# A change to a kernel

A Trainium2 kernel in raw Bass. Each change is traced through the code before it is run; then its result is given, and at the end why.

## The inputs

The reference program's inputs, by name, type and shape:

~~~text
L0_attn_x: float32 [8, 1024, 128]
L0_attn_Qw: float32 [128, 128]
L0_attn_Kw: float32 [128, 128]
L0_attn_Vw: float32 [128, 128]
L0_ffn_Wg: float32 [16, 128]
L0_ffn_bias_corr: float32 [16]
L0_ffn_W1: float32 [16, 64, 128]
L0_ffn_W2: float32 [16, 128, 64]
L0_ffn_Ws1: float32 [128, 128]
L0_ffn_Ws2: float32 [128, 128]
~~~

## The kernel

This version passes the check below. Parts that the changes do not touch are left out, as marked.

~~~python
import itertools
from contextlib import ExitStack
import concourse.bass as bass
from concourse import mybir
F32 = mybir.dt.float32
F32R = mybir.dt.float32r
BF16 = mybir.dt.bfloat16
I32 = mybir.dt.int32
ALU = mybir.AluOpType
ACT = mybir.ActivationFunctionType
AX = mybir.AxisListType
P = 128
# ... lines 13 to 22 left out
class FfnSems:
    def __init__(self, sem, tag):
        self.stat = sem(tag + "stat")
        self.var_done = sem(tag + "var_done")
        self.rstd_done = sem(tag + "rstd_done")
        self.shift_done = sem(tag + "shift_done")
# ... lines 29 to 35 left out
        self.sig_done = sem(tag + "sig_done")
# ... lines 37 to 44 left out
        self.wT_done = sem(tag + "wT_done")
# ... lines 46 to 54 left out
        self.res_done = sem(tag + "res_done")
class AttentionSems:
    def __init__(self, sem):
# ... lines 58 to 63 stand in the diff
        self.zlo_done = sem("a_zlo_done")
        self.q_done = sem("a_q_done")
        self.qhi_done = sem("a_qhi_done")
        self.qlo_done = sem("a_qlo_done")
# ... lines 68 to 79 stand in the diff
    E, I, _ = W1.shape
    NT = B * S // P
    TG = 4
    GT = TG * P
    NG = NT // TG
    F = E * I + Ws1.shape[0]
    NCH = F // P
    NC = E * I // P
    QT = S // P
    EG = E // N_GRP
    UN = 2
    AHEAD = 4
    HB = 3
    RING = 6
# ... lines 94 to 99 stand in the diff
    out_v = out.rearrange("b (t p) d -> p (b t) d", p=P)
    scratch = nc.dram_tensor("scratch", [2, NG, E, GT], F32, kind="Internal").ap()
    with ExitStack() as ctx:
        def sb(name, shape, dt=F32):
            return ctx.enter_context(nc.sbuf_tensor(name, shape, dt))
        def sem(name):
            return ctx.enter_context(nc.semaphore(name))
        x_sb = sb("x_sb", [P, NT + PADT, D])
        w_raw = sb("w_raw", [P, 2 * NCH * P])
# ... lines 109 to 122 left out
        vw = sb("vw", [P, D])
        bias_bc = sb("bias_bc", [P, E])
        ident = sb("ident", [P, P])
# ... lines 126 to 134 left out
        rstd, wroot = roots[:, 0:TG], roots[:, TG:2 * TG]
# ... lines 136 to 141 stand in the diff
        x_hi = sb("x_hi", [P, UN, GT], F32R)
        x_lo = sb("x_lo", [P, UN, GT], F32R)
# ... lines 144 to 159 left out
        wb = sb("wb", [P, UN, NC, GT])
        s_sb = sb("s_sb", [P, RING, GT])
        shared = sb("shared", [P, PR * S])
        shared_r = sb("shared_r", [P, 2 * RING * GT], F32R)
# ... lines 164 to 166 left out
        oT = sb("oT", [P, GT])
        zn = sb("zn", [P, UN, QT, D])
# ... lines 169 to 171 left out
        q_lo = [x_lo[:].rearrange("p u n -> p (u n)"), shared_r[:, S:2 * S]]
        nmax = sb("nmax", [P, UN, QT])
        rsum = sb("rsum", [P, UN, QT])
# ... lines 175 to 183 stand in the diff
        tr_ps = psum[:, 5, :]
        lg_ps = psum[:, 6, 0:P]
# ... lines 186 to 192 stand in the diff
                ends = itertools.accumulate((TG * E,) * 5 + (TG * N_GRP,) * 2 + (E, 2 * TG, TG))
                cut = [home[:, a:b] for a, b in itertools.pairwise((0, *ends))]
# ... lines 195 to 199 left out
                self.bias = cut[7]
# ... lines 201 to 207 stand in the diff
        x_in = [sem(f"x_in{g}") for g in range(4)]
# ... lines 209 to 215 left out
        FF = [FfnSems(sem, "f0_"), FfnSems(sem, "f1_")]
        AT = AttentionSems(sem)
        def wait(eng, s, value):
            if not (isinstance(value, int) and value <= 0):
                eng.wait_ge(s, value)
        def nothing(step):
# ... lines 222 to 224 left out
        def _(sp):
# ... lines 226 to 232 left out
            for g in range(2, 4):
                sp.dma_start(x_sb[:, TG * g:TG * (g + 1), :], x_v[:, TG * g:TG * (g + 1), :]).then_inc(x_in[g], 16)
            sp.dma_start(x_sb[:, 4 * TG:NT, :], x_v[:, 4 * TG:NT, :]).then_inc(x_rest, 16)
            sp.dma_start(qk_raw[:, 0, :], Qw).then_inc(small_in, 16)
            sp.dma_start(qk_raw[:, 1, :], Kw).then_inc(small_in, 16)
# ... lines 238 to 253 stand in the diff
                        cs = slice(half * NC // 2, (half + 1) * NC // 2)
                        for e in range(P // I):
                            src = scratch[phase, bass.ds(n, 1)].rearrange("n (c e) t -> (n e) c t", e=P // I)[e:e + 1, cs, :]
                            sp.dma_start(wb[e * I:(e + 1) * I, u, cs], src.broadcast_to([I, NC // 2, GT])).then_inc(F.w_loaded[u][half], 16)
# ... lines 258 to 276 stand in the diff
        def _(pool):
            nc.gpsimd.memset(ident[:], 0.0).then_inc(self_done, 1)
# ... lines 279 to 285 left out
            nc.gpsimd.memset(x_sb[:, NT:NT + PADT, :], 0.0).then_inc(const_done, 1)
            def inv_std(S_, n, var, out_, readers):
                pool.wait_ge(S_.var_done, n + 1)
                for r, count in readers:
                    wait(pool, r, count)
# ... lines 291 to 296 stand in the diff
                    wait(pool, F.scw_done, g)
                    nc.gpsimd.tensor_tensor(wroot, wsum, neg_half[:, 0:TG], ALU.pow).then_inc(F.norm_done, 1)
# ... lines 299 to 304 left out
                def x_lo_part(g, u):
                    pool.wait_ge(F.xhi_done, g + 1)
                    nc.gpsimd.tensor_tensor(x_lo[:, u, :], x_f[:, u, :], x_hi[:, u, :].bitcast(F32),
                                            ALU.subtract).then_inc(F.xlo_done, 1)
                def inv(n):
                    inv_std(F, n, var, rstd, [(F.xn_done, n), (F.xn2_done, n)])
                def inv_and_norm_root(g):
# ... lines 312 to 316 left out
                    nc.gpsimd.tensor_tensor(roots[:], powers[:], neg_half[:, 0:2 * TG], ALU.pow).then_inc(F.rstd_done, 1)
                def start():
                    inv(0)
                    inv(1)
                    if F is FF[0]:
# ... lines 322 to 338 stand in the diff
                            j = u * NCH + c
                            if c == 1 and not last:
                                inv_and_norm_root(g)
                            if c == 6 and not last:
# ... lines 343 to 358 stand in the diff
            copy = lambda o, i, scale=1.0: nc.scalar.activation(o, i, ACT.Copy, scale=scale)
            sc.dma_start(w2_raw[:, 0:NC, :].rearrange("h c (j i) -> h (c j) i", i=I),
                         W2.rearrange("e h i -> h e i")).then_inc(w2_in, 16)
            sc.dma_start(w2_raw[:, NC, :], Ws2).then_inc(w2_in, 16)
            sc.wait_ge(const_done, 1)
            nc.scalar.activation(warm[:], neg_half[:], ACT.Sigmoid)
            def normalise(F, g, t):
                if t == 0:
                    sc.wait_ge(F.shift_done, g + 1)
                    wait(sc, F.xnT_done, g)
                ins = nc.scalar.activation(xn[:, t, :], x_sb[:, bass.ds(g * TG + t, 1), :].rearrange("p t d -> p (t d)"),
                                           ACT.Identity, bias=shift[:, t:t + 1], scale=rstd[:, t:t + 1])
                if t == TG // 2 - 1:
                    ins.then_inc(F.xn_done, 1)
                if t == TG - 1:
                    ins.then_inc(F.xn2_done, 1)
            def ffn(F, phase):
# ... lines 376 to 391 left out
                def wT_copy(g, src):
                    sc.wait_ge(F.scwT_done, g + 1)
                    wait(sc, F.w_stored, 16 * g)
                    copy(wT[:], src[0:E * TG, 0:P]).then_inc(F.wT_done, 1)
# ... lines 396 to 435 left out
                def start(k):
                    for n in range(PREP):
                        if k == (1, 3, 9, 16)[n]:
                            first_half(n)
                        if k == (2, 4, 10, 17)[n]:
                            x_copy(n, n % UN, tr_ps)
                        if n < 3 and k == (3, 5, 11)[n]:
                            sigmoid(n, n % UN, tr_ps, by_exp=True)
# ... lines 444 to 450 stand in the diff
                    for u in range(UN):
# ... lines 452 to 470 left out
                def run(first_extra, last_extra):
# ... lines 472 to 478 left out
            def attention(close_ffn, start_ffn, lead_ffn):
                A = AT
                def z_hi_copy(b, u, half, src):
                    sc.wait_ge(A.t_done, 2 * b + half + 1)
                    copy(z_hi[:, u, half * 512:half * 512 + 512], src).then_inc(A.zhi_done, 1)
                def q_hi_copy(b, u, half, src):
# ... lines 485 to 557 stand in the diff
                flat = lambda a, k: a[:, 4 * k:4 * k + 4, :].rearrange("p c n -> p (c n)")
                if w < 2:
                    copy(flat(w1_hi, w), src).then_inc(wt_hi, 1)
# ... lines 561 to 569 left out
            def attention_matrix():
                copy(identb[:], ident[:]).then_inc(m_copied, 1)
                sc.wait_ge(m_done, 1)
                copy(m_f[:], o_ps[1][:, 0:P], scale=float(D) ** -0.5).then_inc(m_copied, 1)
                sc.wait_ge(m_copied, 2)
                copy(m_hi[:], m_f[:]).then_inc(m_hi_done, 1)
            sc.wait_ge(const_done, 4)
# ... lines 577 to 586 stand in the diff
            tt = nc.vector.tensor_tensor
            f32 = lambda ap: ap.bitcast(F32)
            v.wait_ge(const_done, 4)
            nc.vector.memset(cand[:, :, E:E + 4], ABSENT).then_inc(FF[0].stat, 1)
            nc.vector.memset(scw[:, E:, :], 0.0).then_inc(FF[0].stat, 1)
            n_const = 2
            v.wait_ge(FF[0].stat, n_const)
            def weights_lo(w):
                v.wait_ge(wt_hi, w + 1)
                src = wt_ps[w]
# ... lines 597 to 609 left out
            def norm_mean(S_, n, bn_, mv_, tiles, base):
                v.wait_ge(S_.stat, base + n * (2 * tiles) + tiles)
                carry(0)
                for t in range(tiles):
                    nc.vector.bn_aggr(mv_[:, t, :], bn_[:, t, :]).then_inc(S_.stat, 1)
            def norm_eps(S_, n, mv_, tiles, base, out_):
                v.wait_ge(S_.stat, base + (n + 1) * (2 * tiles))
                nc.vector.tensor_scalar(out_, mv_[:, 0:tiles, 1], LN_EPS, None, ALU.add).then_inc(S_.var_done, 1)
            def ffn(F, phase):
# ... lines 619 to 621 left out
                def home(g, beyond):
                    return on_sb if phase == 1 and isinstance(g, int) and g <= beyond else on_ps
# ... lines 624 to 631 left out
                def stats(g, tiles):
                    norm_stats(F, bn, g * TG, tiles)
                def mean(g):
                    wait(v, F.shift_done, g)
                    norm_mean(F, g, bn, home(g, PREP).mv, TG, base)
                    norm_eps(F, g, home(g, PREP).mv, TG, base, var)
                def normalise(g, t):
                    v.wait_ge(F.shift_done, g + 1)
                    wait(v, F.xnT_done, g)
                    ins = nc.vector.tensor_scalar(xn[:, t, :], x_sb[:, bass.ds(g * TG + t, 1), :].rearrange("p t d -> p (t d)"),
                                                  rstd[:, t:t + 1], shift[:, t:t + 1], ALU.mult, ALU.add)
                    if t == TG - 1:
                        ins.then_inc(F.xn2_done, 1)
# ... lines 645 to 652 stand in the diff
                    def after(k):
# ... lines 654 to 869 left out
            def attention(close_ffn, start_ffn, lead_ffn):
                A = AT
                def z_lo_part(b, u, half, src):
                    v.wait_ge(A.zhi_done, 2 * b + half + 1)
                    cs = slice(half * 512, half * 512 + 512)
                    tt(z_lo[:, u, cs], src, f32(z_hi[:, u, cs]), ALU.subtract).then_inc(A.zlo_done, 1)
                def q_lo_part(b, u, half, src):
                    v.wait_ge(A.qhi_done, 2 * b + half + 1)
                    cs = slice(half * 512, half * 512 + 512)
                    tt(q_lo[u][:, cs], src, f32(q_hi[u][:, cs]), ALU.subtract).then_inc(A.qlo_done, 1)
                def row_max(b, t, u):
# ... lines 881 to 908 stand in the diff
                        stats(0, 0)
                    if k == 1:
                        stats(0, 1)
# ... lines 912 to 973 stand in the diff
            opening0()
            begin_attention, run_attention, end_attention = attention(close0, start1, lead1)
            run0(nothing, begin_attention)
# ... lines 977 to 980 left out
        def _(pe):
            mm = nc.tensor.matmul
# ... lines 983 to 986 left out
            def weights_transpose(w):
                dst = wt_ps[w]
# ... lines 989 to 1004 left out
            def ffn(F, phase):
# ... lines 1006 to 1018 left out
                def w_transpose(g, dst, sigmoids=0):
                    pe.wait_ge(F.scw_done, g + 1)
                    wait(pe, F.sig_done, sigmoids)
                    wait(pe, F.wT_done, g)
                    nc.tensor.transpose(dst[:, 0:P], scw[:].rearrange("p e t -> p (e t)"), ident[:]).then_inc(F.scwT_done, 1)
# ... lines 1024 to 1046 left out
                def opening():
# ... lines 1048 to 1072 left out
                    w_transpose(1, wT_ps, sigmoids=3)
                    pe.wait_ge(m_copied, 2)
                    lead(AHEAD - 1)
# ... lines 1076 to 1082 stand in the diff
                    if k == 12:
# ... lines 1084 to 1090 stand in the diff
                    for u in range(UN):
                        g = i * UN + u
                        for c in range(NCH):
# ... lines 1094 to 1105 left out
                            if c == 7 and not last:
                                wait(pe, F.xf_done, g + PREP)
                                wait(pe, F.res_done, g)
                                xn_transpose(g + PREP, tr_ps)
# ... lines 1110 to 1117 stand in the diff
                    body(NG // UN - 1, False, True, last_extra)
                def close():
                    o_transpose(NG - 1, NG + 2)
                return opening, start, lead, run, close
# ... lines 1122 to 1131 stand in the diff
                    cs = slice(half * 512, half * 512 + 512)
                    split3(dst, m_hi[:], m_lo[:], z_hi[:, u, cs], z_lo[:, u, cs]).then_inc(A.q_done, 1)
                def score(b, t, u):
                    if t % HQ == 0:
                        pe.wait_ge(A.qlo_done, 2 * b + t // HQ + 1)
                    wait(pe, A.exp_done, QT * b + t - 1)
                    dst = sc_ps[t % 2]
                    w = (t + 1) * P
                    qs = slice(t * P, (t + 1) * P)
                    for c0 in range(0, w, 512):
                        c1 = min(c0 + 512, w)
# ... lines 1143 to 1246 stand in the diff
            opening0()
            begin_attention, run_attention, end_attention = attention(close0, start1, lead1)
# ... lines 1249 to 1270 left out
~~~

## The check

Each version is built for the chip and then run in the instruction-level simulator with its race detector on. The run must end, and the outputs must be finite and agree with the reference within bounds. A version can fail by a data race, a semaphore race, a deadlock, NaN or inf, wrong values, a read of memory that it has not written, or a refusal by the build. The simulator fills memory that was never written with NaN and refuses most reads of bytes that still belong to an earlier tile. The race detector takes semaphore waits and drains, with what follows from them, as order. Queue order serves between TensorE's matmuls and transposes, except in the row-tile case below; on another engine it does not order a compute instruction's write after an earlier compute instruction's read, whatever the distance. It also counts as data races, when nothing orders them, two engines on one PSUM bank and 32-partition quadrant, reads included; two matmuls from different row tiles of one tiling mode into one bank and quadrant; and two Pool instructions in which different Q7 cores both read or both write the same 16 partitions, the cores being counted from each operand's start partition. A wait on an engine's compute instruction covers its earlier compute instructions. Most reads of SBUF or PSUM bytes last written under another tensor's name are refused, padding included.

## Change 1, to the kernel above

~~~diff
--- before.py
+++ after.py
@@ -58,6 +58,7 @@
         self.stat = sem("a_stat")
         self.var_done = sem("a_var_done")
         self.rstd_done = sem("a_rstd_done")
+        self.shift_done = sem("a_shift_done")
         self.zn_done = sem("a_zn_done")
         self.t_done = sem("a_t_done")
         self.zhi_done = sem("a_zhi_done")
@@ -68,12 +69,13 @@
         self.sc_done = sem("a_sc_done")
         self.max_done = sem("a_max_done")
         self.exp_done = sem("a_exp_done")
-        self.tp_done = sem("a_tp_done")
-        self.pT_done = sem("a_pT_done")
-        self.u_done = sem("a_u_done")
+        self.blocks_done = sem("a_blocks_done")
+        self.moved = [sem(f"a_moved{r}") for r in range(4)]
+        self.mixed = sem("a_mixed")
         self.uT_done = sem("a_uT_done")
         self.out_done = sem("a_out_done")
         self.rinv_done = sem("a_rinv_done")
+        self.scaled = sem("a_scaled")
         self.fin_done = sem("a_fin_done")
 def macaron_kernel(nc, x, Qw, Kw, Vw, Wg, bias_corr, W1, W2, Ws1, Ws2, out):
     B, S, D = x.shape
@@ -94,6 +96,10 @@
     WHOLE = (5,)
     PREP = 4
     PR = 4
+    ZHOME = (0, 2, 1, 0, 2, 1, 0, 1)
+    Q = 32
+    NQ = P // Q
+    MOVES = NQ * NQ * 16
     PADT = 3 * TG
     assert D == P and Ws1.shape[0] == P and NCH * UN % RING == 0 and NCH * UN % HB == 0 and NG % UN == 0 and PADT >= QT >= 2 * TG
     x_v = x.rearrange("b (t p) d -> p (b t) d", p=P)
@@ -136,6 +142,7 @@
         a_bn = sb("a_bn", [P, QT, 6])
         a_mv = sb("a_mv", [P, QT, 2])
         a_rstd = sb("a_rstd", [P, QT])
+        a_shift = sb("a_shift", [P, QT])
         shift = sb("shift", [P, TG])
         xn = sb("xn", [P, TG, D])
         x_f = sb("x_f", [P, UN, GT])
@@ -175,9 +182,24 @@
         rinv = sb("rinv", [P, 2, QT // 2])
         prob = shared[:].rearrange("p (r n) -> p r n", r=PR)
         HQ = QT // 2
-        pT = [w_raw[:, 0:HQ * HQ * P].rearrange("p (k q) -> p k q", k=HQ),
-              wb[:, 1].rearrange("p c n -> p (c n)")[:, 0:QT * HQ * P].rearrange("p (k q) -> p k q", k=QT)]
-        uT = s_sb[:, AHEAD:AHEAD + 2, :]
+        HP = QT // 2
+        keys = [2 * r + 2 for r in range(HP)]
+        size = [NQ * n * 2 * Q for n in keys]
+        late = sb("late", [P, size[2]])
+        s_flat = s_sb[:].rearrange("p r n -> p (r n)")
+        wb_flat = wb[:, 1].rearrange("p c n -> p (c n)")
+        r_tail = shared_r[:, 2 * S:2 * S + size[0] + size[1]].bitcast(F32)
+        sent = [s_flat[:, 0:size[0]], s_flat[:, size[0]:size[0] + size[1]], late[:], wb_flat[:, 0:size[3]]]
+        got = [r_tail[:, 0:size[0]], r_tail[:, size[0]:], wb_flat[:, size[3]:size[3] + size[2]], w_raw[:, 0:size[3]]]
+        sent = [ap.rearrange("p (j x) -> p j x", j=NQ) for ap in sent]
+        got = [ap.rearrange("p (i x) -> p i x", i=NQ) for ap in got]
+        z_homes = [zn[:, 0], zn[:, 1], x_f[:].rearrange("p u (t d) -> p (u t) d", d=D)]
+        def z_home(b):
+            return z_homes[ZHOME[b]]
+        def uT(b, half):
+            if half == 0:
+                return wb_flat[:, size[3] + size[2]:size[3] + size[2] + GT]
+            return late[:, 0:GT] if b == B - 1 else s_sb[:, RING - 1, :]
         psum = ctx.enter_context(nc.psum_tensor("psum", [P, 8, 512], F32))
         up_ps = [psum[:, b, :] for b in range(HB)]
         o_ps = [psum[:, 3, :], psum[:, 4, :]]
@@ -186,7 +208,6 @@
         wT_ps = psum[:, 6, P:2 * P]
         v_ps = psum[:, 7, :]
         sc_ps = [psum[:, 0:2, :].rearrange("p a n -> p (a n)"), psum[:, 2:4, :].rearrange("p a n -> p (a n)")]
-        tp_ps = psum[:, 4:6, :].rearrange("p a n -> p (a n)")
         misc_ps = psum[:, 6, :]
         class RouteTiles:
             def __init__(self, home):
@@ -201,7 +222,7 @@
                 self.mv = per_tile(cut[8])
                 self.wsum = cut[9]
         on_sb, on_ps = RouteTiles(rt_sb[:]), RouteTiles(v_ps)
-        q_ps, z_ps = psum[:, 1, :], psum[:, 3, :]
+        half_ps = psum[:, 4, :]
         u_ps = psum[:, 7, :]
         wt_ps = [psum[:, b, :] for b in (0, 1, 3, 4, 2)]
         N_SETS = len(wt_ps)
@@ -238,16 +259,19 @@
             sp.dma_start(vw[:], Vw).then_inc(small_in, 16)
             def ffn(phase):
                 F = FF[phase]
-                def spread(n, u):
+                def keep(n):
                     sp.wait_ge(F.wT_done, n + 1)
                     row = scratch[phase, bass.ds(n, 1)].rearrange("n e (t p) -> (n e t) p", p=P)
                     sp.dma_start(row, wT[:]).then_inc(F.w_stored, 16)
+                def spread(n, u):
                     sp.wait_ge(F.w_stored, 16 * (n + 1))
                     if phase == 1 and isinstance(n, int) and n < UN:
                         if n == 0:
                             sp.wait_ge(FF[0].s_done, NG * NCH)
                         else:
-                            sp.wait_ge(AT.u_done, 2 * B)
+                            sp.wait_ge(AT.mixed, HP * B - 1)
+                            sp.wait_ge(AT.moved[HP - 1], MOVES * B)
+                            sp.wait_ge(AT.out_done, 2 * B - 1)
                     if not (isinstance(n, int) and n < 2):
                         sp.wait_ge(F.s_done, NCH * (n - 2) + NC)
                     for half in range(2):
@@ -258,19 +282,40 @@
                 def store(g):
                     sp.wait_ge(F.res_done, g + 1)
                     sp.dma_start(out_v[:, bass.ds(g * TG, TG), :], x_sb[:, bass.ds(g * TG, TG), :]).then_inc(stored, 16)
-                for n in range(2 * UN):
+                if phase == 1:
+                    last = B - 1
+                    move(last, 0)
+                    move(last, 1)
+                    keep(0)
+                    move(last, 2)
+                    spread(0, 0)
+                    move(last, 3)
+                    keep(1)
+                    spread(1, 1)
+                for n in range(0 if phase == 0 else UN, 2 * UN):
+                    keep(n)
                     spread(n, n % UN)
                     if phase == 1 and n == 2 * UN - 1:
                         store(n - 3)
                 with sp.Fori(2, NG // UN) as i:
                     for u in range(UN):
+                        keep(i * UN + u)
                         spread(i * UN + u, u)
                         if phase == 1:
                             store(i * UN + u - 3)
                 if phase == 1:
                     for g in range(NG - 3, NG):
                         store(g)
+            def move(b, r):
+                sp.wait_ge(AT.blocks_done, QT * b + 2 * r + 2)
+                wait(sp, AT.mixed, HP * (b - 1) + r + 1)
+                for i in range(NQ):
+                    for j in range(NQ):
+                        sp.dma_start(got[r][j * Q:(j + 1) * Q, i], sent[r][i * Q:(i + 1) * Q, j]).then_inc(AT.moved[r], 16)
             ffn(0)
+            for b in range(B - 1):
+                for r in range(HP):
+                    move(b, r)
             ffn(1)
             sp.wait_ge(stored, 16 * NG)
         @block.gpsimd
@@ -291,6 +336,10 @@
                 nc.gpsimd.tensor_tensor(out_, var, neg_half[:, 0:out_.shape[1]], ALU.pow).then_inc(S_.rstd_done, 1)
             def attention_inv(b):
                 inv_std(AT, b, a_mv[:, :, 1], a_rstd[:], [(AT.zn_done, 2 * b)])
+            def finish(b, half):
+                pool.wait_ge(AT.scaled, 2 * b + half + 1)
+                xs = x_sb[:, b * QT + half * HQ:b * QT + (half + 1) * HQ, :].rearrange("p t d -> p (t d)")
+                nc.gpsimd.tensor_tensor(xs, oT[:], xs, ALU.add).then_inc(AT.fin_done, 1)
             def ffn(F):
                 def norm_root(g):
                     pool.wait_ge(F.wsum_done, g + 1)
@@ -322,17 +371,25 @@
                         x_lo_part(0, 0)
                         norm_root(0)
                         inv(2)
+                        x_lo_part(1, 1)
+                        inv(3)
+                        norm_root(1)
                     else:
+                        finish(B - 3, 0)
                         attention_inv(B - 1)
+                        finish(B - 3, 1)
                         inv(2)
                         x_lo_part(0, 0)
                         norm_root(0)
-                    x_lo_part(1, 1)
-                    inv(3)
-                    norm_root(1)
+                        x_lo_part(1, 1)
+                        finish(B - 2, 0)
+                        finish(B - 2, 1)
+                        inv(3)
+                        norm_root(1)
+                        finish(B - 1, 0)
                     for m in range(AHEAD):
                         lo_part(m, m)
-                def body(i, last):
+                def body(i, first, last):
                     for u in range(UN):
                         g = i * UN + u
                         for c in range(NCH):
@@ -343,16 +400,21 @@
                                 x_lo_part(g + 2, u)
                             if last and F is FF[0] and j == 4:
                                 attention_inv(0)
+                            if first and F is FF[1] and j == 5:
+                                finish(B - 1, 1)
                             if not (last and j + AHEAD >= UN * NCH):
                                 lo_part(i * (UN * NCH) + j + AHEAD, (j + AHEAD) % (UN * NCH))
                 start()
-                body(0, False)
+                body(0, True, False)
                 with pool.Fori(1, NG // UN - 1) as i:
-                    body(i, False)
-                body(NG // UN - 1, True)
+                    body(i, False, False)
+                body(NG // UN - 1, False, True)
             ffn(FF[0])
-            with pool.Fori(1, B - 1) as b:
-                attention_inv(b)
+            attention_inv(1)
+            for b in range(1, B - 2):
+                finish(b - 1, 0)
+                attention_inv(b + 1)
+                finish(b - 1, 1)
             ffn(FF[1])
         @block.scalar
         def _(sc):
@@ -444,7 +506,7 @@
                         if n < 2 and k == (8, 9)[n]:
                             x_hi_copy(n, n)
                         if n < 2 and k == (12, 16)[n]:
-                            wT_copy(n, (tr_ps, u_ps)[n])
+                            wT_copy(n, tr_ps[:, n * P:(n + 1) * P])
                 def lead(c):
                     square(c, c)
                 def body(i, first, last, extra):
@@ -485,73 +547,91 @@
                     sc.wait_ge(A.q_done, 2 * b + half + 1)
                     copy(q_hi[u][:, half * 512:half * 512 + 512], src).then_inc(A.qhi_done, 1)
                 def uT_copy(b, half):
-                    sc.wait_ge(A.u_done, 2 * b + half + 1)
+                    sc.wait_ge(A.mixed, HP * b + 2 * half + 2)
                     wait(sc, A.out_done, 2 * (b - 1) + half + 1)
-                    copy(uT[:, half, :], u_ps).then_inc(A.uT_done, 1)
+                    copy(uT(b, half), u_ps).then_inc(A.uT_done, 1)
                 def exp(b, t, u):
                     m = QT * b + t
                     sc.wait_ge(A.max_done, m + 1)
-                    wait(sc, A.tp_done, m + 1 - PR)
+                    wait(sc, A.blocks_done, m + 1 - PR)
                     w = (t + 1) * P
                     nc.scalar.activation(prob[:, t % PR, 0:w], sc_ps[t % 2][:, 0:w], ACT.Exp, bias=nmax[:, u, t:t + 1],
                                          accum_out=rsum[:, u, t:t + 1]).then_inc(A.exp_done, 1)
-                def pT_copy(b, t):
-                    m = QT * b + t
-                    half, q0 = t // HQ, (t % HQ) * P
-                    sc.wait_ge(A.tp_done, m + 1)
-                    if t % HQ == 0:
-                        wait(sc, A.u_done, 2 * (b - 1) + half + 1)
-                    copy(pT[half][:, 0:t + 1, q0:q0 + P],
-                         tp_ps[:, 0:(t + 1) * P].rearrange("p (k q) -> p k q", q=P)).then_inc(A.pT_done, 1)
+                def normalise_z(b, half):
+                    sc.wait_ge(A.shift_done, b + 1)
+                    earlier = [o for o in range(b) if ZHOME[o] == ZHOME[b]]
+                    if earlier:
+                        sc.wait_ge(A.mixed, HP * (earlier[-1] + 1))
+                    for t in range(half * HQ, (half + 1) * HQ):
+                        ins = nc.scalar.activation(z_home(b)[:, t, :], x_sb[:, b * QT + t, :], ACT.Identity,
+                                                   bias=a_shift[:, t:t + 1], scale=a_rstd[:, t:t + 1])
+                    ins.then_inc(A.zn_done, 1)
+                def scale_out(b, half):
+                    sc.wait_ge(A.out_done, 2 * b + half + 1)
+                    sc.wait_ge(A.rinv_done, 2 * b + half + 1)
+                    wait(sc, A.fin_done, 2 * b + half)
+                    src = (misc_ps, half_ps)[half]
+                    for t in range(HQ):
+                        ins = copy(oT[:, t * P:(t + 1) * P], src[:, t * P:(t + 1) * P], scale=rinv[:, half, t:t + 1])
+                    ins.then_inc(A.scaled, 1)
                 def begin(k):
+                    if k == 7:
+                        normalise_z(0, 0)
+                    if k == 8:
+                        normalise_z(0, 1)
                     if k == 10:
                         z_hi_copy(0, 0, 0, misc_ps)
                     if k == 13:
                         z_hi_copy(0, 0, 1, u_ps)
                     if k == 16:
                         q_hi_copy(0, 0, 0, misc_ps)
-                def body(i, first, last):
-                    for u in range(UN):
-                        b = i * UN + u
-                        old = not (first and u == 0)
-                        new = not (last and u == UN - 1)
-                        for t in range(QT):
-                            if t == 0 and not old:
-                                close_ffn()
-                            if t >= 2:
-                                pT_copy(b, t - 2)
-                            elif old:
-                                pT_copy(b - 1, QT + t - 2)
-                            if t == 7 and new:
-                                q_hi_copy(b + 1, 1 - u, 0, misc_ps)
-                            exp(b, t, u)
-                            if t == (3 if old else 2):
-                                q_hi_copy(b, u, 1, q_ps)
-                            if t == 3 and old:
-                                uT_copy(b - 1, 1)
-                            if t == 0 and old:
-                                uT_copy(b - 1, 0)
-                            if t == 1 and old:
-                                z_hi_copy(b, u, 1, z_ps)
-                            if t == 5 and new:
-                                z_hi_copy(b + 1, 1 - u, 0, misc_ps)
-                            if last:
-                                start_ffn(u * QT + t)
+                def body(b, u, old, new, last):
+                    for t in range(QT):
+                        if t == 0 and not old:
+                            close_ffn()
+                        if t == 5 and old:
+                            uT_copy(b - 1, 1)
+                        if t == 7 and new:
+                            q_hi_copy(b + 1, 1 - u, 0, misc_ps)
+                        exp(b, t, u)
+                        if t == 0 and old:
+                            uT_copy(b - 1, 0)
+                        if t == 1 and old:
+                            z_hi_copy(b, u, 1, half_ps)
+                        if t == 2 and old:
+                            scale_out(b - 1, 0)
+                        if t == 3:
+                            q_hi_copy(b, u, 1, half_ps)
+                        if t == 4 and new:
+                            normalise_z(b + 1, 0)
+                        if t == 5 and new:
+                            z_hi_copy(b + 1, 1 - u, 0, misc_ps)
+                            normalise_z(b + 1, 1)
+                        if t == 6 and old:
+                            scale_out(b - 1, 1)
+                        if last:
+                            start_ffn(u * QT + t)
                 def run():
-                    body(0, True, False)
-                    with sc.Fori(1, B // UN - 1) as i:
-                        body(i, False, False)
-                    body(B // UN - 1, False, True)
+                    for b in range(B):
+                        body(b, b % UN, b > 0, b < B - 1, b >= B - UN)
                     uT_copy(B - 1, 0)
-                    pT_copy(B - 1, QT - 2)
-                    pT_copy(B - 1, QT - 1)
                     start_ffn(16)
-                    for c in range(AHEAD - 1):
+                    sc.wait_ge(A.blocks_done, QT * B - 2)
+                    lead_ffn(0)
+                    scale_out(B - 1, 0)
+                    for c in range(1, AHEAD - 1):
                         lead_ffn(c)
-                    uT_copy(B - 1, 1)
                     start_ffn(17)
+                    sc.wait_ge(A.blocks_done, QT * B)
                     lead_ffn(AHEAD - 1)
-                return begin, run
+                def end(k):
+                    if k == 3:
+                        uT_copy(B - 1, 1)
+                    if k == 5:
+                        scale_out(B - 1, 1)
+                    if k == 8:
+                        sc.wait_ge(A.fin_done, 2 * B)
+                return begin, run, end
             def weights_hi(w):
                 sc.wait_ge(wt_done, w + 1)
                 src = wt_ps[w]
@@ -577,10 +657,10 @@
             opening0, _, _, run0, close0 = ffn(FF[0], 0)
             _, start1, lead1, run1, close1 = ffn(FF[1], 1)
             opening0()
-            begin_attention, run_attention = attention(close0, start1, lead1)
+            begin_attention, run_attention, end_attention = attention(close0, start1, lead1)
             run0(nothing, begin_attention)
             run_attention()
-            run1(nothing, nothing)
+            run1(end_attention, nothing)
             close1()
         @block.vector
         def _(v):
@@ -645,8 +725,8 @@
                 def route(g, u, part):
                     done = [sum(STEPS[:part])]
                     score = scores[:, u]
-                    T = home(g, PREP - 2)
-                    first_on_ps = PREP - 1 if phase == 1 else 0
+                    T = home(g, PREP - 1)
+                    first_on_ps = PREP if phase == 1 else 0
                     def do(ins):
                         ins.then_inc(F.route, 1)
                         done[0] += 1
@@ -881,28 +961,28 @@
                     v.wait_ge(A.sc_done, QT * b + t + 1)
                     nc.vector.tensor_reduce(nmax[:, u, t:t + 1], sc_ps[t % 2][:, 0:(t + 1) * P], AX.X, ALU.max,
                                             negate=True).then_inc(A.max_done, 1)
+                def transpose_blocks(b, t):
+                    v.wait_ge(A.exp_done, QT * b + t + 1)
+                    r = t // 2
+                    wait(v, A.moved[r], MOVES * b)
+                    to = sent[r].rearrange("p j (k t q) -> p k j t q", t=2, q=Q)[:, 0:t + 1, :, t % 2, :]
+                    nc.vector.transpose(to, prob[:, t % PR, 0:(t + 1) * P].rearrange("p (k j q) -> p k j q", j=NQ, q=Q)
+                                        ).then_inc(A.blocks_done, 1)
                 def stats(b, half):
                     norm_stats(A, a_bn, b * QT, range(half * HQ, (half + 1) * HQ))
                 def mean(b):
+                    wait(v, A.shift_done, b)
+                    norm_mean(A, b, a_bn, a_mv, QT, 0)
+                def eps(b):
+                    norm_eps(A, b, a_mv, QT, 0, a_mv[:, :, 1])
+                def z_shift(b):
+                    v.wait_ge(A.rstd_done, b + 1)
                     wait(v, A.zn_done, 2 * b)
-                    norm_mean(A, b, a_bn, a_mv, QT, 0)
-                def normalise(b, u, half):
-                    v.wait_ge(A.rstd_done, b + 1)
-                    wait(v, A.u_done, 2 * (b - 1))
-                    for t in range(half * HQ, (half + 1) * HQ):
-                        ins = nc.vector.tensor_scalar(zn[:, u, t, :], x_sb[:, bass.ds(b * QT + t, 1), :].rearrange("p t d -> p (t d)"),
-                                                      a_mv[:, t, 0:1], a_rstd[:, t:t + 1], ALU.subtract, ALU.mult)
-                    ins.then_inc(A.zn_done, 1)
-                def finish(b, u, half):
+                    nc.vector.scalar_tensor_tensor(a_shift[:], a_mv[:, :, 0], -1.0, a_rstd[:], ALU.mult, ALU.mult).then_inc(A.shift_done, 1)
+                def sum_inverse(b, u, half):
                     v.wait_ge(A.exp_done, QT * b + (half + 1) * HQ)
+                    wait(v, A.scaled, 2 * (b - 1) + half + 1)
                     nc.vector.reciprocal(rinv[:, half, :], rsum[:, u, half * HQ:(half + 1) * HQ]).then_inc(A.rinv_done, 1)
-                    v.wait_ge(A.out_done, 2 * b + half + 1)
-                    v.wait_ge(A.rinv_done, 2 * b + half + 1)
-                    for t in range(HQ):
-                        xs = x_sb[:, bass.ds(b * QT + half * HQ + t, 1), :].rearrange("p t d -> p (t d)")
-                        ins = nc.vector.scalar_tensor_tensor(xs, misc_ps[:, t * P:(t + 1) * P], rinv[:, half, t:t + 1], xs,
-                                                             ALU.mult, ALU.add)
-                    ins.then_inc(A.fin_done, 1)
                 def begin(k):
                     if k == 0:
                         v.wait_ge(FF[0].res_done, S // GT)
@@ -912,62 +992,60 @@
                     if k == 2:
                         mean(0)
                     if k == 3:
-                        norm_eps(A, 0, a_mv, QT, 0, a_mv[:, :, 1])
-                    if k == 7:
-                        normalise(0, 0, 0)
-                    if k == 9:
-                        normalise(0, 0, 1)
+                        eps(0)
+                    if k == 6:
+                        z_shift(0)
                     if k == 11:
                         z_lo_part(0, 0, 0, misc_ps)
                     if k == 14:
                         z_lo_part(0, 0, 1, u_ps)
                     if k == 17:
                         q_lo_part(0, 0, 0, misc_ps)
-                def body(i, first, last):
-                    for u in range(UN):
-                        b = i * UN + u
-                        old = not (first and u == 0)
-                        new = not (last and u == UN - 1)
-                        for t in range(QT):
-                            if t == 5 and old:
-                                finish(b - 1, 1 - u, 1)
-                            row_max(b, t, u)
-                            if t == 0 and not old:
-                                close_ffn()
-                                v.wait_ge(FF[0].res_done, NG)
-                            if t < 2 and new:
-                                stats(b + 1, t)
-                            if t == 2 and old:
-                                z_lo_part(b, u, 1, z_ps)
-                                finish(b - 1, 1 - u, 0)
-                            if t == 2 and new:
-                                mean(b + 1)
-                            if t == 3 and new:
-                                norm_eps(A, b + 1, a_mv, QT, 0, a_mv[:, :, 1])
-                            if t == (3 if old else 2):
-                                q_lo_part(b, u, 1, q_ps)
-                            if t == 3 and new:
-                                normalise(b + 1, 1 - u, 0)
-                            if t == 5 and new:
-                                z_lo_part(b + 1, 1 - u, 0, misc_ps)
-                                normalise(b + 1, 1 - u, 1)
-                            if t == 7 and new:
-                                q_lo_part(b + 1, 1 - u, 0, misc_ps)
-                            if last:
-                                start_ffn(u * QT + t)
+                def body(b, u, old, new, last):
+                    for t in range(QT):
+                        row_max(b, t, u)
+                        if t == 0 and not old:
+                            close_ffn()
+                            v.wait_ge(FF[0].res_done, NG)
+                        if t == 7 and new:
+                            q_lo_part(b + 1, 1 - u, 0, misc_ps)
+                        if t == 2 and old:
+                            z_lo_part(b, u, 1, half_ps)
+                        if t == 3:
+                            q_lo_part(b, u, 1, half_ps)
+                        if t > 0:
+                            transpose_blocks(b, t - 1)
+                        elif old:
+                            transpose_blocks(b - 1, QT - 1)
+                        if t == 1 and old:
+                            sum_inverse(b - 1, 1 - u, 1)
+                        if t < 2 and new:
+                            stats(b + 1, t)
+                        if t == 1 and new:
+                            mean(b + 1)
+                        if t == 2 and new:
+                            eps(b + 1)
+                        if t == 4 and new:
+                            z_shift(b + 1)
+                        if t == 5:
+                            sum_inverse(b, u, 0)
+                        if t == 5 and new:
+                            z_lo_part(b + 1, 1 - u, 0, misc_ps)
+                        if last:
+                            start_ffn(u * QT + t)
                 def run():
-                    body(0, True, False)
-                    with v.Fori(1, B // UN - 1) as i:
-                        body(i, False, False)
-                    body(B // UN - 1, False, True)
-                    b, u = B - 1, (B - 1) % UN
+                    for b in range(B):
+                        body(b, b % UN, b > 0, b < B - 1, b >= B - UN)
+                    transpose_blocks(B - 1, QT - 1)
+                    sum_inverse(B - 1, (B - 1) % UN, 1)
                     start_ffn(16)
-                    finish(b, u, 0)
+                    v.wait_ge(A.moved[0], MOVES * B)
+                    v.wait_ge(A.moved[1], MOVES * B)
                     for c in range(AHEAD):
                         lead_ffn(c)
                 def end(k):
-                    if k == 0:
-                        finish(B - 1, (B - 1) % UN, 1)
+                    if k == 8:
+                        v.wait_ge(A.uT_done, 2 * B)
                 return begin, run, end
             opening0, _, _, run0, close0 = ffn(FF[0], 0)
             _, start1, lead1, run1, close1 = ffn(FF[1], 1)
@@ -1076,7 +1154,8 @@
                 def start(k):
                     for n in range(PREP):
                         if k == (2, 4, 10, 17)[n]:
-                            pe.wait_ge(*((AT.pT_done, QT * (B - 2)), (F.sig_done, 1), (AT.pT_done, QT * (B - 1)), (AT.pT_done, QT * B))[n])
+                            if n > 0:
+                                pe.wait_ge(*((F.sig_done, 1), (F.sig_done, 2), (F.wT_done, 2))[n - 1])
                             xn_transpose(n, tr_ps)
                         if n < 3 and k == (3, 5, 11)[n]:
                             logits(n, n % UN, tr_ps)
@@ -1084,7 +1163,7 @@
                         pe.wait_ge(F.sig_done, 3)
                         w_transpose(0, tr_ps)
                     if k == 16:
-                        w_transpose(1, u_ps)
+                        w_transpose(1, tr_ps[:, P:2 * P])
                 def lead(c):
                     up(0, c, c, c, 0)
                 def body(i, first, last, extra):
@@ -1110,8 +1189,6 @@
                             down(g, c, m, j, u)
                             extra(j)
                 def run(first_extra, last_extra):
-                    if phase == 1:
-                        pe.wait_ge(AT.pT_done, QT * B)
                     body(0, True, False, first_extra)
                     with pe.Fori(1, NG // UN - 1) as i:
                         body(i, False, False, nothing)
@@ -1122,10 +1199,11 @@
             def attention(close_ffn, start_ffn, lead_ffn):
                 A = AT
                 N1 = FF[1]
-                def z_transpose(b, u, half, dst):
+                def z_transpose(b, half, dst):
                     pe.wait_ge(A.zn_done, 2 * b + half + 1)
+                    wait(pe, A.scaled, 2 * (b - 2) + half + 1)
                     for t in range(HQ):
-                        ins = nc.tensor.transpose(dst[:, t * P:(t + 1) * P], zn[:, u, half * HQ + t, :], ident[:])
+                        ins = nc.tensor.transpose(dst[:, t * P:(t + 1) * P], z_home(b)[:, half * HQ + t, :], ident[:])
                     ins.then_inc(A.t_done, 1)
                 def q_product(b, u, half, dst):
                     pe.wait_ge(A.zlo_done, 2 * b + half + 1)
@@ -1143,104 +1221,77 @@
                         ins = split3(dst[:, c0:c1], q_hi[u][:, qs], q_lo[u][:, qs], z_hi[:, u, c0:c1], z_lo[:, u, c0:c1],
                                      stop=(c1 < w))
                     mm(dst[:, t * P:w], identb[:], maskb[:], start=False, stop=True).then_inc(A.sc_done, 1)
-                def prob_transpose(b, t):
-                    m = QT * b + t
-                    pe.wait_ge(A.exp_done, m + 1)
-                    wait(pe, A.pT_done, m)
-                    if t == HQ and isinstance(b, int) and b >= B - 2:
-                        pe.wait_ge(*((N1.sig_done, 2), (N1.wT_done, 1))[b - (B - 2)])
-                    for k in range(t + 1):
-                        ins = nc.tensor.transpose(tp_ps[:, k * P:(k + 1) * P], prob[:, t % PR, k * P:(k + 1) * P], ident[:])
-                    ins.then_inc(A.tp_done, 1)
-                def mix(b, u, half, k0, k1):
-                    last = (half + 1) * HQ
-                    if k0 == 0:
-                        pe.wait_ge(A.pT_done, QT * b + last)
-                        wait(pe, A.uT_done, 2 * b + half)
-                    for k in range(k0, k1):
-                        q0 = max(0, k - half * HQ) * P
-                        ins = mm(u_ps[:, q0:], zn[:, u, k, :], pT[half][:, k, q0:], start=(k == 0), stop=(k == last - 1))
-                    if k1 == last:
-                        ins.then_inc(A.u_done, 1)
+                def mix(b, r):
+                    pe.wait_ge(A.moved[r], MOVES * (b + 1))
+                    if r % 2 == 0:
+                        wait(pe, A.uT_done, 2 * b + r // 2)
+                    to = u_ps[:, r % 2 * 2 * P:(r % 2 + 1) * 2 * P].rearrange("p (i t q) -> p i t q", i=NQ, t=2)
+                    p_ = got[r].rearrange("p i (k t q) -> p k i t q", t=2, q=Q)
+                    for key in range(keys[r]):
+                        t0 = 1 if key == keys[r] - 1 else 0
+                        ins = mm(to[:, :, t0:, :], z_home(b)[:, key, :], p_[:, key, :, t0:, :], start=(key == 0),
+                                 stop=(key == keys[r] - 1))
+                    ins.then_inc(A.mixed, 1)
                 def values(b, half):
                     pe.wait_ge(A.uT_done, 2 * b + half + 1)
-                    if half == 0 and not (isinstance(b, int) and b == B - 1):
-                        pe.wait_ge(A.qlo_done, 2 * b + 3)
-                    else:
-                        pe.wait_ge(A.fin_done, 2 * b + half)
+                    dst = (misc_ps, half_ps)[half]
                     for t in range(HQ):
-                        ins = mm(misc_ps[:, t * P:(t + 1) * P], uT[:, half, t * P:(t + 1) * P], vw[:], start=True, stop=True)
+                        u_t = uT(b, half).rearrange("p (r i t q) -> p r t i q", r=2, i=NQ, t=2)[:, t // 2, t % 2]
+                        ins = mm(dst[:, t * P:(t + 1) * P], u_t, vw[:], start=True, stop=True)
                     ins.then_inc(A.out_done, 1)
                 def begin(k):
                     if k == 10:
-                        z_transpose(0, 0, 0, misc_ps)
+                        z_transpose(0, 0, misc_ps)
                     if k == 12:
-                        z_transpose(0, 0, 1, u_ps)
+                        z_transpose(0, 1, u_ps)
                     if k == 15:
                         q_product(0, 0, 0, misc_ps)
-                def body(i, first, last):
-                    for u in range(UN):
-                        b = i * UN + u
-                        old = not (first and u == 0)
-                        new = not (last and u == UN - 1)
-                        for t in range(QT):
-                            if t == 0 and old:
-                                prob_transpose(b - 1, QT - 2)
-                            score(b, t, u)
-                            if t == 7 and new:
-                                q_product(b + 1, 1 - u, 0, misc_ps)
-                            if t == 0 and not old:
-                                close_ffn()
-                            if t == 2 and not old:
-                                pe.wait_ge(FF[0].res_done, NG)
-                            if t >= 2:
-                                prob_transpose(b, t - 2)
-                            elif t == 1 and old:
-                                prob_transpose(b - 1, QT - 1)
-                            if t == 1 and old:
-                                values(b - 1, 0)
-                                pe.wait_ge(A.exp_done, QT * b)
-                                z_transpose(b, u, 1, z_ps)
-                            if t == (3 if old else 2):
-                                pe.wait_ge(A.exp_done, QT * b + 1)
-                                q_product(b, u, 1, q_ps)
-                            if t == 2 and old:
-                                mix(b - 1, 1 - u, 1, 0, HQ)
-                            if t == 3 and old:
-                                mix(b - 1, 1 - u, 1, HQ, QT)
-                            if t == 4 and old:
-                                values(b - 1, 1)
-                            if t == 5 and new:
-                                wait(pe, A.fin_done, 2 * b)
-                                z_transpose(b + 1, 1 - u, 0, misc_ps)
-                            if t == 7:
-                                mix(b, u, 0, 0, HQ)
-                            if last:
-                                start_ffn(u * QT + t)
+                def body(b, u, old, new, last):
+                    for t in range(QT):
+                        score(b, t, u)
+                        if t == 0 and not old:
+                            close_ffn()
+                        if t == 1 and old:
+                            z_transpose(b, 1, half_ps)
+                            values(b - 1, 0)
+                        if t == 3:
+                            q_product(b, u, 1, half_ps)
+                        if t == 3 and old:
+                            mix(b - 1, 2)
+                        if t == 4 and old:
+                            mix(b - 1, 3)
+                        if t == 5 and new:
+                            z_transpose(b + 1, 0, misc_ps)
+                        if t == 5 and old:
+                            values(b - 1, 1)
+                        if t == 7 and new:
+                            q_product(b + 1, 1 - u, 0, misc_ps)
+                        if t == 7:
+                            mix(b, 0)
+                            mix(b, 1)
+                        if last:
+                            start_ffn(u * QT + t)
                 def run():
                     pe.wait_ge(m_ready, 1)
-                    body(0, True, False)
-                    with pe.Fori(1, B // UN - 1) as i:
-                        body(i, False, False)
-                    body(B // UN - 1, False, True)
-                    b, u = B - 1, (B - 1) % UN
-                    prob_transpose(b, QT - 2)
-                    values(b, 0)
+                    for b in range(B):
+                        body(b, b % UN, b > 0, b < B - 1, b >= B - UN)
+                    pe.wait_ge(A.exp_done, QT * B - 1)
+                    lead_ffn(0)
+                    lead_ffn(1)
+                    values(B - 1, 0)
+                    start_ffn(16)
                     pe.wait_ge(A.exp_done, QT * B)
-                    lead_ffn(0)
-                    prob_transpose(b, QT - 1)
-                    start_ffn(16)
-                    for c in range(1, AHEAD - 1):
-                        lead_ffn(c)
-                    pe.wait_ge(N1.wT_done, UN)
-                    mix(b, u, 1, 0, QT)
+                    lead_ffn(2)
+                    mix(B - 1, 2)
                     start_ffn(17)
                     lead_ffn(AHEAD - 1)
                 def end(k):
-                    if k == 0:
+                    if k == 1:
+                        mix(B - 1, 3)
+                    if k == 4:
                         values(B - 1, 1)
-                    if k == 1:
-                        pe.wait_ge(A.fin_done, 2 * B)
+                    if k == 8:
+                        pe.wait_ge(A.scaled, 2 * B)
                 return begin, run, end
             opening0, _, _, run0, close0 = ffn(FF[0], 0)
             _, start1, lead1, run1, close1 = ffn(FF[1], 1)
~~~

### Trace

1. The hunks in order.
 - Semaphores: `shift_done`, `blocks_done`, `moved[4]`, `mixed`, `scaled` are added; `tp_done`, `pT_done`, `u_done` go.
 - Constants `ZHOME`, `Q`, `NQ`, `MOVES`; new SBUF `a_shift` and `late`.
 - `pT` and the old `uT` go. `sent`, `got`, `z_homes` and `uT(b, half)` are carved from `s_sb`, `late`, `wb`, `shared_r`, `w_raw`, `zn`, `x_f`.
 - PSUM: `tp_ps`, `q_ps`, `z_ps` go; `half_ps` is bank 4.
 - SP: `keep`/`spread` split, and a `move` of 16 DMAs per row pair.
 - Pool: `finish` adds `oT` into `x_sb`; the attention loop unrolled.
 - Scalar: `wT_copy` source, `normalise_z`, `scale_out`, new `end`.
 - Vector: `transpose_blocks`, `z_shift`, `sum_inverse`; the route home bound moves.
 - PE: `prob_transpose` goes; `mix` and `values` are rewritten.

2. Shapes. Halves of 512 columns over `HQ` tiles of 128 give HQ = 4, QT = 8, S = 1024. ZHOME has eight entries, matching B = 8, hence NG = 16. `keys` = 2, 4, 6, 8 and `size` = 4·n·64 = 512, 1024, 1536, 2048 words. `sent[0]` is `s_sb` words 0–511, `sent[1]` 512–1535, `sent[2]` all 1536 words of `late`, `sent[3]` `wb[:,1]` 0–2047. `got[2]` is `wb` 2048–3583 and `uT(b,0)` 3584–4095, the same 4096-word reach the old `pT[1]` had. `got[0]` and `got[1]` lie at `shared_r` 2048–3583 and `got[3]` at `w_raw` 0–2047 of at least 2304. None of these overlap. `late` costs 6 KiB per partition; the total cannot be formed because most allocations are left out.

3. Is the block transpose arithmetic right? For tile t, `transpose_blocks` takes prob viewed p k j q and writes `sent[r]` at (j, k, t%2, q). Query block i stays in partitions 32i..32i+31, each 32×32 block turned, so those partitions now index keys. `move` sends `sent[r][i*Q:(i+1)*Q, j]` to `got[r][j*Q:(j+1)*Q, i]`, placing key 32j+kk on its own partition with query block i in the free dimension. `mix` reads p k i t q and contracts with `z_home(b)[:, key, :]`. Its output (i t q) is undone in `values` by "p (r i t q) -> p r t i q". The values are right. The Trainium skill's VectorE page gives exactly this 32×32-block behaviour for a DVE transpose.

4. Do the two groups in `u_ps` spoil each other? r=0 finishes all keys before r=1 starts at columns 256–511; r=1's start clears bits only, not data (PSUM page). Key 0 writes all 256 columns and the last key adds only t=1. Closed.

5. Can the DMA counts be met by the wrong increments? `MOVES` = 4·4·16 = 256. `mix(b, r)` waits `moved[r]` ≥ 256(b+1), and `move(b+1, r)` first waits `mixed` ≥ 4b+r+1, so the sixteen DMAs of the next batch are issued only after the full count. The wait always needs every increment. For `sent` reuse, `transpose_blocks` waits `wait(v, A.moved[r], MOVES * b)`. Closed.

6. `z_home` reuse: homes 0,2,1,0,2,1,0,1. For b=3, `earlier[-1]` = 0 and the wait is mixed ≥ 4; for b=7, the earlier user is 5 and the wait is mixed ≥ 24. b=4 is the last user of `x_f`; its `mix(4,3)` is at b=5, t=4 in PE order, ahead of `xn_transpose(0)` at k=2 of b=6, on whose result `x_copy(0)` depends. Closed as far as printed.

7. Does Pool's new order stall? `finish(5,0)` wants scaled 11, which `scale_out(5,0)` gives at b=6, t=2, from out_done 11 (PE, t=1), rinv_done 11 (b=5, t=5) and fin_done 10 (`finish(4,1)`, already earlier on Pool). `attention_inv(7)` follows, needed by `z_shift(7)` at t=4. `finish(6,1)` wants scaled 14, given at b=7, t=6; `inv(3)` then serves `first_half(3)` at k=16. The vector step that awaits rstd 4 is left out, so its exact k cannot be checked.

8. Bank 4: `q_product(0,0,1,half_ps)` at t=3 finishes before the vector and scalar reads of t=3; `z_transpose(b,1,half_ps)` waits scaled ≥ 2(b-2)+2, the previous `values(b-2,1)` reader. `values(b-1,1)` at t=5 comes after `q_product` at t=3 in PE order, but the reader of that product matters: `uT_copy(b-1,1)` at scalar t=5 follows `q_hi_copy` at t=3, and `values` waits uT_done. For the vector `q_lo_part`, `score(b,4)` waits qlo_done 2b+2. Closed.

9. The new name: who writes every byte of `late` before its first read? `sent[2]` is viewed as j, (k=6, t=2, q=32), 384 words per j. The writers at b=0 are `transpose_blocks(0,4)` and `transpose_blocks(0,5)`, through `[:, 0:t + 1, :, t % 2, :]`. For t=4 it writes k = 0..4 in the t=0 columns. For t=5 it writes k = 0..5 in the t=1 columns. The 32 words at k=5, t=0 of each j (offsets 320–351 of 384) are written by neither.

10. Is that gap read? `move(0, 2)` waits blocks_done ≥ 6, then issues `sp.dma_start(got[r][j * Q:(j + 1) * Q, i], sent[r][i * Q:(i + 1) * Q, j])`. The source is the whole 384-word row, so offsets 320–351 are read. `mix` later skips them with `t0 = 1`, but the DMA has already read them.

11. Could anything else have filled them? `late` is allocated by this change. Its only other use is `uT(B - 1, 1)`, written at the very end and only in words 0–511. No memset of `late` is added in any hunk. The same hole exists in `sent[0]` and `sent[1]` (in `s_sb`) and `sent[3]` (in `wb`), but the first feed-forward pass writes `wb` by DMA and uses `s_sb` as its ring, under those same names; those bytes hold old finite values. Only `late` is virgin, and the simulator fills it with NaN.

12. Remaining tail. SP's `spread(1,1)` waits mixed 31, moved[3] 2048 and out_done 15, which free `sent[3]`, `got[2]` and `uT(7,0)` in `wb[:,1]`. `uT(7,1)` overwrites `late` after mixed 32, hence after moved[2]. `oT` is protected by scalar's fin_done 16 at k=8. Nothing further found.

13. Weighing. The unwritten words in `late` are read on every schedule, in the first batch, by the first DMA of `move(0,2)`. The ordering elsewhere closes where printed. The remaining doubt is whether a plain copy of unused bytes is reported; the check lists a read of memory not written as a failure, and a later consumer is not required. The forecast is a failure by an uninitialised read of `late`.

Verdict before the run: it reads memory that it has not written, or goes out of bounds (chance of passing: 21 in 100).

### Result

The version was refused by the build.

~~~text
AssertionError: matmul: the stationary operand (lhsT) lowers to [[8192, 128], [64, 4], [1, 32]], which must be a [K, M] pattern with exactly one free dimension (got 3 dims including the partition dim); slice or rearrange lhsT so its free dims merge (the compiler back end: "RHS AP can only have one free dimension")
  line 1301, in _: run_attention()
  line 1277, in run: body(b, b % UN, b > 0, b < B - 1, b >= B - UN)
  line 1256, in body: values(b - 1, 0)
  line 1240, in values: ins = mm(dst[:, t * P:(t + 1) * P], u_t, vw[:], start=True, stop=True)
~~~

## Trying a fix

The message shows the stationary operand of `values` as `[[8192, 128], [64, 4], [1, 32]]`: 128 partitions, then two free dimensions, where a build allows one. `mix` writes each 256-column part of `u_ps` in the order `(i t q)`, with steps 64, 32 and 1. `uT_copy` keeps that order, so the `u_t` line, new in this change, must gather four 32-word runs at a step of 64. They cannot merge.

This repair puts each tile's 128 queries side by side. Doing it in `mix` leaves `uT_copy` a plain copy: output order `(t i q)`, with the moving operand walked the same way. Tile t then starts at `t * P`.

Steps 9 to 11 found a separate gap, which the build hid: words of `late` are sent by `move(0, 2)` before any write. One early memset fills them, covered by the existing wait for `n_const`.

~~~diff
--- before.py
+++ after.py
@@ -668,4 +668,5 @@
             f32 = lambda ap: ap.bitcast(F32)
             v.wait_ge(const_done, 4)
+            nc.vector.memset(late[:], 0.0)
             nc.vector.memset(cand[:, :, E:E + 4], ABSENT).then_inc(FF[0].stat, 1)
             nc.vector.memset(scw[:, E:, :], 0.0).then_inc(FF[0].stat, 1)
@@ -1226,9 +1227,9 @@
                     if r % 2 == 0:
                         wait(pe, A.uT_done, 2 * b + r // 2)
-                    to = u_ps[:, r % 2 * 2 * P:(r % 2 + 1) * 2 * P].rearrange("p (i t q) -> p i t q", i=NQ, t=2)
-                    p_ = got[r].rearrange("p i (k t q) -> p k i t q", t=2, q=Q)
+                    to = u_ps[:, r % 2 * 2 * P:(r % 2 + 1) * 2 * P].rearrange("p (t i q) -> p t i q", i=NQ, t=2)
+                    p_ = got[r].rearrange("p i (k t q) -> p k t i q", t=2, q=Q)
                     for key in range(keys[r]):
                         t0 = 1 if key == keys[r] - 1 else 0
-                        ins = mm(to[:, :, t0:, :], z_home(b)[:, key, :], p_[:, key, :, t0:, :], start=(key == 0),
+                        ins = mm(to[:, t0:, :, :], z_home(b)[:, key, :], p_[:, key, t0:, :, :], start=(key == 0),
                                  stop=(key == keys[r] - 1))
                     ins.then_inc(A.mixed, 1)
@@ -1237,6 +1238,5 @@
                     dst = (misc_ps, half_ps)[half]
                     for t in range(HQ):
-                        u_t = uT(b, half).rearrange("p (r i t q) -> p r t i q", r=2, i=NQ, t=2)[:, t // 2, t % 2]
-                        ins = mm(dst[:, t * P:(t + 1) * P], u_t, vw[:], start=True, stop=True)
+                        ins = mm(dst[:, t * P:(t + 1) * P], uT(b, half)[:, t * P:(t + 1) * P], vw[:], start=True, stop=True)
                     ins.then_inc(A.out_done, 1)
                 def begin(k):
~~~

The stationary slice becomes 128 adjacent words, one free dimension, and the products and their values stay the same. The moving operand of `mix` now has three free dimensions, t, i and q, which the build may judge differently. The memset adds no semaphore count and no space, and the stat wait orders it before the transposes. The larger risk is a race or deadlock in the long rewritten schedule, never yet run and partly left out of print. Chance of passing: 54 in 100.

The patched version passed the check.

The run confirms that the build accepts both the flat slice and the reordered `mix`, and that the check passes; the patched version was not run on a chip. The patch cures the fault and keeps the block exchange. Another way keeps the moving walk `p k i t q` and lays out only the output differently, viewing `u_ps` as `"p (t i q) -> p i t q"`: both operands are then still walked i, t, q. The memset of `late`, one more Vector instruction, was not tested alone, so its need is not proven. It changes no value: `mix` skips the words at k=5, t=0 through `t0 = 1`, so the memset only gives the DMA written bytes to read.

## Why change 1 failed

The deciding rule comes from the message: a stationary operand has exactly one free dimension, so the steps left after slicing must merge. Before the change `uT[:, half, t * P:(t + 1) * P]` was a flat slice, because `pT_copy` had already laid each tile's queries side by side. The new slice and the new output order in `mix` are needed together: the slice alone would mix queries of different tiles.

On a chip. The build refuses this version, so no program exists and nothing reaches a chip.

The trace in hindsight. Step 3 is right about the values but stopped short. It checked that `"p (r i t q) -> p r t i q"` undoes the layout written by `mix`, and did not ask whether that view is legal as lhsT. The move from a flat slice to a split pattern is printed in the diff.

Steps 9 to 11 read the gap in `late` correctly: words 320–351 of each 384-word row are unwritten when `move(0, 2)` sends them. The build stopped first, and the patched version fills them, so no run shows what the check makes of that read. Step 13 ranked it first without asking what the build would refuse, so the verdict expected a failure but named the wrong kind.

To carry over. When a change gives a matmul a new pattern for its stationary operand, write out its step and count pairs and check that the free dims merge into one; value correctness of the permutation does not show it.
